# A change to a kernel

A Trainium2 kernel in Tile. Each change is traced through the code before it is run; then its result is given, and at the end why.

## The inputs

From the reference program:

~~~python
kernel_name = 'mk_hybrid_d1_jaxref_r8_64bb93'
~~~

The reference program's inputs, by name, type and shape:

~~~text
L0_attn_a_x: float32 [8, 512, 128]
L0_attn_a_Wq: float32 [128, 128]
L0_attn_a_Wk: float32 [128, 128]
L0_attn_a_Wv: float32 [128, 128]
L0_attn_a_Wb: float32 [16, 128]
L0_attn_a_Wo: float32 [128, 128]
L0_attn_a_conv_q: float32 [128, 4]
L0_attn_a_conv_k: float32 [128, 4]
L0_attn_a_conv_v: float32 [128, 4]
L0_attn_a_o_norm_w: float32 [8]
L0_attn_b_Wq: float32 [128, 128]
L0_attn_b_Wk: float32 [128, 128]
L0_attn_b_Wv: float32 [128, 128]
L0_attn_b_Wo: float32 [128, 128]
L0_attn_b_bo: float32 [128]
L0_ffn_Wg: float32 [128, 8]
L0_ffn_W1: float32 [8, 128, 256]
L0_ffn_W2: float32 [8, 256, 128]
~~~

## The kernel

This version passes the check below. Parts that the changes do not touch are left out, as marked.

~~~python
from contextlib import ExitStack
import concourse.bass as bass
import concourse.tile as tile
from concourse import mybir
from concourse.masks import make_identity
from concourse._compat import with_exitstack
F32 = mybir.dt.float32
BF16 = mybir.dt.bfloat16
I32 = mybir.dt.int32
AF = mybir.ActivationFunctionType
ALU = mybir.AluOpType
AX = mybir.AxisListType
PSUM = bass.MemoryType.PSUM
DRAM = bass.MemoryType.DRAM
P = 128
NH = 16
HD = 8
NB = 8
CH = 64
HB = 4
NE = 8
NF = 256
NBK = 15
V1 = HD + 1
TK = 4
SUB = 4
LANES = 4
LEAD = 4
WTS = 4
GENERAL = 5
SETS = 3
AHEAD = 8
DENSE = ('g6', 'f7', 'g7')
BIG = float(1 << 30)
LN_EPS = 1e-5
ATT_A_EPS = 1e-6
ATT_B_EPS = 1e-5
TABLES = ("exp", "silu", "sqrt")
TABLE_OF = {AF.Exp: "exp", AF.Tanh: "exp", AF.Silu: "silu", AF.Sqrt: "sqrt"}
class Event:
    at = None
class Weaver:
    def __init__(self):
        self.clock = {}
        self.table = None
        self.now, self.on, self.lag = 0.0, None, 0.0
        self.live = []
        self.rank = 0
    def took(self, engine, us, lag=0.1, table=None, lands=0.0):
        start = max(self.clock.get(engine, 0.0), self.now if engine == self.on else self.seen())
        if table and table != self.table:
            self.table = table
            start += 1.3
        self.clock[engine] = start + us
        self.now, self.on, self.lag = start + us + lands, engine, lag
    def seen(self):
        return self.now + self.lag
    def goes_on(self, at):
        if at > self.seen():
            self.now, self.on, self.lag = at, None, 0.0
    def spawn(self, stream, rank=None):
        ended = Event()
        def run():
            yield from stream
            ended.at = self.seen()
        state = self.now, self.on, self.lag
        self.live.append([state, self.rank if rank is None else rank, run(), None])
        return ended
    def run(self):
        def start(one):
            (at, was_on, lag), rank, _, on = one
            if isinstance(on, Event):
                return max(at + lag, on.at), rank
            if on in TABLES:
                loading = 1.3 if on != self.table else 0.0
                return max(at + (lag if was_on != "ACT" else 0.0), self.clock.get("ACT", 0.0)) + loading, rank
            return max(at + (lag if was_on != on else 0.0), self.clock.get(on, 0.0)), rank
        while self.live:
            able = [r for r in self.live if not isinstance(r[3], Event) or r[3].at is not None]
            assert able, "all streams wait"
            one = min(able, key=start)
            self.now, self.on, self.lag = one[0]
            if isinstance(one[3], Event):
                self.goes_on(one[3].at)
            self.rank = one[1]
            try:
                one[3] = next(one[2])
            except StopIteration:
                self.live.remove(one)
            if isinstance(one[3], int):
                one[1], one[3] = one[3], None
            one[0] = self.now, self.on, self.lag
class Slots:
    def __init__(self, weaver, pool, shape, key, n, held=None):
        self.weaver, self.pool, self.shape, self.key, self.held = weaver, pool, shape, key, held
        self.free = [(0.0, i) for i in range(n)]
        self.freed = Event()
        self.taken = {}
    def take(self, name):
        while not self.free:
            yield self.freed
        at, i = min(self.free)
        self.free.remove((at, i))
        self.weaver.goes_on(at)
        if self.held:
            t = self.held[i]
        else:
            t = self.pool.tile(self.shape, F32, tag=f"{self.key}{i}", name=f"{self.key}_{name}")
        self.taken[id(t)] = t, i
        return t
    def give(self, t):
        _, i = self.taken.pop(id(t))
        self.free.append((self.weaver.seen(), i))
        self.freed.at = self.weaver.seen()
        self.freed = Event()
class Timed:
    def __init__(self, weaver, engine, key):
        self.weaver, self.engine, self.key = weaver, engine, key
    def __getattr__(self, op):
        call = getattr(self.engine, op)
        def issue(*args, **kw):
            r = call(*args, **kw)
            self.weaver.took(*duration(self.key, op, args, kw))
            return r
        return issue
def free_size(ap):
    n = 1
    for d in ap.shape[1:]:
        n *= d
    return n
def duration(key, op, args, kw):
    if op == "dma_start":
        return key, 0.4, 0.0, None, 2.6
    if op == "value_load":
        return key, 0.75, 0.0
    if op == "indirect_dma_start":
        return key, 1.3, 0.0, None, 3.0
    if key == "PE":
        if op == "transpose":
            return key, 0.2, 0.15
        return key, max(free_size(args[2]) * 1.95e-3, 0.32), 0.15
    out = args[0] if args else kw["out"]
    n = free_size(out)
    if op == "tensor_reduce":
        n = free_size(args[1])
    if key == "ACT":
        table = TABLE_OF.get(args[2]) if op == "activation" else None
        return key, (0.39 if "bias" in kw else 0.2) + n * 0.76e-3, 0.1, table
    if key == "POOL" and ALU.pow in args:
        return key, 1.05, 0.1
    if key == "POOL":
        return key, 0.15 + n * (1.8e-3 if n > 512 else 2.2e-3), 0.1
    if op == "reciprocal":
        return key, 0.15 + n * 6.5e-3, 0.0
    if op == "bn_stats":
        return key, 0.28, 0.0
    return key, 0.16 + n * 1.04e-3, 0.0
@with_exitstack
def kernel_body(
    ctx: ExitStack,
    tc: tile.TileContext,
    x: bass.AP,
    a_wT: bass.AP,
    a_woT: bass.AP,
    a_conv: bass.AP,
    a_onorm: bass.AP,
    b_wT: bass.AP,
    b_woT: bass.AP,
    b_bo: bass.AP,
    f_wg: bass.AP,
    f_w1: bass.AP,
    f_w2: bass.AP,
    out: bass.AP,
):
    nc = tc.nc
    B, T, D = x.shape
    NCH = T // CH
    ND = NH * HD
    const = ctx.enter_context(tc.tile_pool(name="const", bufs=1))
    dram = ctx.enter_context(tc.tile_pool(name="dram", bufs=2, space=DRAM))
    xp = ctx.enter_context(tc.tile_pool(name="xp", bufs=LEAD + 2))
    work = ctx.enter_context(tc.tile_pool(name="work", bufs=1))
    small = ctx.enter_context(tc.tile_pool(name="small", bufs=1))
    pair = ctx.enter_context(tc.tile_pool(name="pair", bufs=2))
    slots = ctx.enter_context(tc.tile_pool(name="slots", bufs=1))
    ps = ctx.enter_context(tc.tile_pool(name="ps", bufs=1, space=PSUM))
    factors = ps.tile([P, 2, 2, SUB, TK, HD], F32, name="factors")
    weaver = Weaver()
    spawn = weaver.spawn
    pe = Timed(weaver, nc.tensor, "PE")
    dve = Timed(weaver, nc.vector, "DVE")
    act = Timed(weaver, nc.scalar, "ACT")
    pool = Timed(weaver, nc.gpsimd, "POOL")
    sp = Timed(weaver, nc.sync, "SP")
    wa = const.tile([P, 3 * D + NH], F32, name="wa")
    nc.sync.dma_start(wa, a_wT)
    cw = const.tile([P, 3, 4], F32, name="cw")
    nc.scalar.dma_start(cw, a_conv)
    woa = const.tile([P, D], F32, name="woa")
    nc.scalar.dma_start(woa, a_woT)
    onw = const.tile([P, 1], F32, name="onw")
    nc.scalar.dma_start(onw, a_onorm)
    wg = const.tile([P, NE + 1], F32, name="wg")
    nc.scalar.dma_start(wg[:, 0:NE], f_wg)
    nc.vector.memset(wg[:, NE:], 1.0 / D)
    w12 = dram.tile([NE, P, 2 * NF], F32, name="w12", bufs=1)
    wb = const.tile([P, 3 * D], F32, name="wb")
    wob = const.tile([P, D], F32, name="wob")
    bob = const.tile([P, D], F32, name="bob")
    ident = const.tile([P, P], F32, name="ident")
    make_identity(nc, ident)
    centre = const.tile([P, P], F32, name="centre")
    nc.vector.tensor_scalar(centre, ident, 1.0 / D, None, ALU.subtract)
    squares = const.tile([P, D], BF16, name="squares")
    nc.vector.tensor_scalar(woa, woa, onw, None, ALU.mult)
    tri = const.tile([P, P], F32, name="tri")
    nc.gpsimd.memset(tri, 1.0)
    nc.gpsimd.affine_select(
        out=tri, in_=tri, compare_op=ALU.is_ge, fill=0.0, base=0, pattern=[[1, P]], channel_multiplier=-1
    )
    nc.gpsimd.memset(tri[0:CH, CH:P], 0.0)
    hmask = const.tile([P, ND + NH], F32, name="hmask")
    nc.gpsimd.memset(hmask, 1.0)
    for lo, w in ((0, HD), (ND, 1)):
        hm = hmask[:, lo : lo + NH * w].rearrange("p (h e) -> p h e", e=w)
        nc.gpsimd.affine_select(
            out=hm, in_=hm, compare_op=ALU.is_ge, fill=0.0, base=0,
            pattern=[[-HD, NH], [0, w]], channel_multiplier=1,
        )
        nc.gpsimd.affine_select(
            out=hm, in_=hm, compare_op=ALU.is_ge, fill=0.0, base=HD - 1,
            pattern=[[HD, NH], [0, w]], channel_multiplier=-1,
        )
    rank = const.tile([P, HB, NE], F32, name="rank")
    for e in range(NE):
        nc.vector.memset(rank[:, :, e : e + 1], float(NE - e))
    earlier = const.tile([P, P], BF16, name="earlier")
    ones = const.tile([P, P], BF16, name="ones")
    below = const.tile([P, NE + 1, NE], F32, name="below")
    first = const.tile([1, NBK, NE - 1], F32, name="first")
    helds = [const.tile([P, HB + 1, NE], BF16, name=f"held_{i}") for i in range(SETS)]
    rows_by_expert = [
        [dram.tile([NBK * P, D], F32, name=f"{way}_{i}", bufs=1) for way in ("there", "back")]
        for i in range(SETS)
    ]
    def blocks(rows):
        return rows.rearrange("(i p) d -> p i d", p=P)
    mhalf = const.tile([P, HB], F32, name="mhalf")
    nc.gpsimd.memset(mhalf, -0.5)
    wc = const.tile([P, 3, 4, D], F32, name="wc")
    late = const.tile([P, NB, 3], F32, name="late")
    nc.gpsimd.memset(late, 0.0)
    sbd = const.tile([P, NB, ND + NH], F32, name="sbd")
    v1s = [const.tile([P, ND + NH], F32, name=f"v1_{i}") for i in range(3)]
    for i in range(3):
        nc.gpsimd.memset(v1s[i][:, ND:], 1.0)
    def held_in(n, shape, key, pool_=slots):
        return Slots(weaver, pool_, shape, key, n)
    banks = held_in(GENERAL, [P, 512], "s", ps)
    long_banks = held_in(7 - GENERAL, [P, 512], "y", ps)
    ys = held_in(4, [P, NB, CH], "y")
    sts = held_in(2, [P, TK + 1, (SUB + 1) * HD * HD + 16], "st")
    def by_step(t):
        t = t[:, :, 0 : (SUB + 1) * HD * HD]
        return t.rearrange("p i (s m d) -> p s i m d", s=SUB + 1, m=HD)
# ... lines 266 to 271 left out
    qss = held_in(1, [P, (NH + 2) * HD * HD], "qs")
    qTs = held_in(2, [P, P], "qT")
    nds = held_in(2, [P, ND + NH], "nd")
    dns = held_in(2, [P, NH], "dn")
    ups = held_in(1, [P, 2, ND + NH], "up")
    xsTs = held_in(3, [P, HB * P], "xsT")
    hTs = held_in(3, [P, HB * P], "hT")
    ybs = held_in(2, [P, HB, D], "yb")
    xns = held_in(LANES + 1, [P, HB, D], "xn")
    ms = [held_in(3, [P, HB, D], f"m{i}") for i in range(SETS)]
    wts = held_in(SETS * WTS, [P, 2 * NF], "wt")
    ahead = [Slots(weaver, None, None, "ahead", AHEAD, list(range(AHEAD))) for _ in range(SETS)]
    sets = Slots(weaver, None, None, "set", SETS, list(range(SETS)))
    def loading_later_weights():
        for w, by in ((wb, b_wT), (wob, b_woT), (bob, b_bo.to_broadcast([P, D]))):
            yield "SP"
            sp.dma_start(w, by)
        fire("wb")
        zero = yield from ms[0].take("zero")
        yield "POOL"
        pool.memset(zero, 0.0)
        yield "POOL"
        pool.memset(earlier, 1.0)
        nc.gpsimd.affine_select(
            out=earlier, in_=earlier, compare_op=ALU.is_gt, fill=0.0, base=0, pattern=[[1, P]],
            channel_multiplier=-1,
        )
        nc.gpsimd.memset(ones, 1.0)
        nc.gpsimd.memset(below, 0.0)
        for e in range(1, NE + 1):
            nc.gpsimd.memset(below[:, e, 0:e], 1.0)
        for i in range(NBK):
            nc.gpsimd.memset(first[:, i, :], float(P * i))
        for held in helds:
            nc.gpsimd.memset(held[:, HB, :], 0.0)
        for half in range(2):
            es = slice(half * NE // 2, (half + 1) * NE // 2)
            for to, by in [(slice(0, NF), f_w1[es])] + [
                (slice(NF + f * D, NF + (f + 1) * D), f_w2[es, f * P : (f + 1) * P, :])
                for f in range(2)
            ]:
                yield "SP"
                sp.dma_start(w12[es, :, to], by)
                weaver.took("SP", 1.5)
        for xd, _ in rows_by_expert:
            for g in range(0, NBK, 4):
                n = min(4, NBK - g)
                yield "SP"
                sp.dma_start(blocks(xd)[:, g : g + n, :], zero[:, 0:n, :])
                weaver.now -= 2.6
        weaver.now += 2.6
        ms[0].give(zero)
    def weights_of_taps():
        for s in range(3):
            pt = yield from banks.take(f"wa_{s}")
            yield "PE"
            pe.transpose(pt[:, 0:P], wa[:, s * D : (s + 1) * D], ident)
            wT = yield from ys.take(f"wT_{s}")
            wT4 = wT.rearrange("p b t -> p (b t)").rearrange("p (k d) -> p k d", k=4)
            for k in range(4):
                yield "DVE"
                dve.tensor_scalar(wT4[:, k], pt[:, 0:P], cw[:, s, k : k + 1], None, ALU.mult)
            banks.give(pt)
            pt = yield from banks.take(f"wc_{s}")
            yield "PE"
            for k in range(4):
                pe.transpose(pt[:, k * P : (k + 1) * P], wT4[:, k], ident)
            yield "ACT"
            act.copy(wc[:, s].rearrange("p k d -> p (k d)"), pt)
            banks.give(pt)
            ys.give(wT)
    def centred(w, n, name):
        pt = yield from banks.take(f"cw_{name}")
        yield "PE"
        pe.matmul(pt[:, 0:n], centre, w, start=True, stop=True)
        yield "ACT"
        act.copy(w, pt[:, 0:n])
        banks.give(pt)
    xts = {}
    done = {}
    def fired(*key):
        return done.setdefault(key, Event())
    def fire(*key):
        fired(*key).at = weaver.seen()
    def all_of(events):
        for e in events:
            yield e
    def layer_norm(xt, name, tag):
        st = small.tile([P, HB, 6], F32, tag="st" + tag, name=f"st_{name}")
        mv = small.tile([P, HB, 2], F32, tag="mv" + tag, name=f"mv_{name}")
# ... lines 362 to 365 left out
        rs = small.tile([P, 2, HB], F32, tag="rs" + tag, name=f"rs_{name}")
# ... lines 367 to 372 left out
        xn = work.tile([P, HB, D], F32, tag="xn" + tag, name=f"xn_{name}")
# ... lines 374 to 380 left out
    def inverse_deviation(xt, mean, name, tag):
        ss = small.tile([P, HB], F32, tag="ss" + tag, name=f"ss_{name}")
# ... lines 383 to 387 left out
        rs = small.tile([P, HB], F32, tag="rs" + tag, name=f"rs_{name}")
# ... lines 389 to 396 left out
    def transposed(src, dst, name, n=HB):
        pt = yield from banks.take(f"pt_{name}")
        yield "PE"
        for j in range(n):
            pe.transpose(pt[:, j * P : (j + 1) * P], src[:, j, :], ident)
        yield "ACT"
        act.copy(dst[:, 0 : n * P], pt[:, 0 : n * P])
        banks.give(pt)
    def in_units(dram, c, i):
        return dram[:, c * CH : (c + 1) * CH, :].rearrange("(j i) t d -> i t j d", i=2)[i]
    NS = CH // TK
    ready = {}
    resident = []
    def prepare(c):
        n = f"a{c}"
        scr = dram.tile([3, NB, NH * HD, CH], F32, tag="scr", name=f"scr_{c}")
        scb = dram.tile([NB, NH, CH], F32, tag="scb", name=f"scb_{c}")
        xt = xp.tile([P, HB, D], F32, tag="x", name=f"x_{n}")
# ... lines 415 to 419 left out
        xnT = work.tile([P, NB, CH + 3], F32, tag="xnTa", name=f"xnT_{n}")
        pt = yield from banks.take(f"pt_{n}")
        yield "PE"
        for j in range(HB):
            pe.transpose(pt[:, j * P : (j + 1) * P], xn[:, j, :], ident)
        yield "ACT"
        act.copy(xnT[:, :, 0:3], late)
        act.copy(xnT[:, :, 3:], pt.rearrange("p (b t) -> p b t", b=NB))
        banks.give(pt)
        if c + 1 < NCH:
            yield "ACT"
            act.copy(late, xnT[:, :, CH:])
        qk = pair.tile([P, 2, HD, CH], F32, tag="qk", name=f"qk_{c}", bufs=1)
        vv = pair.tile([P, HD, CH], F32, tag="vv", name=f"vv_{c}", bufs=1)
        be = pair.tile([P, CH], F32, tag="be", name=f"be_{c}", bufs=1)
        kq = pair.tile([P, 2, CH, HD], F32, tag="kq", name=f"kq_{c}")
        sq = [pair.tile([P, CH, HD], F32, tag=f"t8{s}", name=f"sq_{c}_{s}", bufs=1) for s in range(2)]
        nrm = pair.tile([P, 2, CH], F32, tag="nrm", name=f"nrm_{c}")
        def beta():
            pb = yield from banks.take(f"pb_{n}")
            bt = yield from ys.take(f"bt_{n}")
            yield "PE"
            pe.matmul(pb[:NH, :], wa[:, 3 * D :], xnT[:, :, 3:], start=True, stop=True)
            yield "exp"
            act.activation(
# ... lines 445 to 452 left out
        def convolved(s):
            yield tapped[0]
            pp = yield from banks.take(f"pp_{n}_{s}")
            for k in range(4):
                yield "PE"
                pe.matmul(
                    pp, wc[:, s, k, :], xnT[:, :, k : k + CH], start=(k == 0), stop=(k == 3)
# ... lines 460 to 480 left out
        def norms(s):
            yield landed[0 if s else 3]
            yield "DVE"
            dve.tensor_reduce(nrm[:, s], sq[s], AX.X, ALU.add)
            yield "DVE"
            dve.tensor_scalar(nrm[:, s], nrm[:, s], ATT_A_EPS * ATT_A_EPS, None, ALU.max)
        of_queries = spawn(norms(0))
        yield from norms(1)
        rk = pair.tile([P, CH], F32, tag="rk", name=f"rk_{c}", bufs=1)
# ... lines 490 to 493 left out
        br = pair.tile([P, CH], F32, tag="br", name=f"br_{c}", bufs=1)
# ... lines 495 to 499 left out
        W = pair.tile([P, CH, 2 * HD], F32, tag="W", name=f"W_{c}")
        dve.tensor_tensor(W[:, :, 0:HD], kn, rk.unsqueeze(2).to_broadcast([P, CH, HD]), ALU.mult)
        yield landed[1]
        yield "DVE"
        dve.tensor_tensor(
            W[:, :, HD:].rearrange("p t m -> p m t"), vv,
            br.unsqueeze(1).to_broadcast([P, HD, CH]), ALU.mult,
        )
        steps = "p (s i) d -> p s i d"
        W4, k4, q4 = (t.rearrange(steps, i=TK) for t in (W, kn, qn))
        W2, k2 = (t.rearrange(steps, i=2) for t in (W, kn))
        NP = CH // 2
        spare = pair.tile([P, CH, HD], F32, tag="t81", name=f"spare_{c}", bufs=1)
        w01 = spare.rearrange("p t d -> p (t d)").rearrange("p (s d) -> p s d", s=NP)
        pr = spare[:, 0:NP]
        kk = pair.tile([P, CH], F32, tag="kk", name=f"kk_{c}", bufs=1)
# ... lines 516 to 520 left out
        dve.tensor_tensor(
            w01, W2[:, :, 0, :], kk[:, 0:NP].unsqueeze(2).to_broadcast([P, NP, 2 * HD]), ALU.mult
        )
        yield "DVE"
        dve.tensor_tensor(W2[:, :, 1, :], W2[:, :, 1, :], w01, ALU.add)
        pr = spare.rearrange("p (s i j) d -> p s i j d", i=2, j=2)
        for i in range(2):
            yield "DVE"
            dve.tensor_tensor(
                pr[:, :, i], k4[:, :, 0:2, :],
                W4[:, :, 2 + i, 0:HD].unsqueeze(2).to_broadcast([P, NS, 2, HD]), ALU.mult,
            )
        kk2 = kk.rearrange("p (s i j) -> p s i j", i=2, j=2)
# ... lines 534 to 536 left out
        for j in range(2):
            yield "DVE"
            dve.tensor_tensor(
                taken, W4[:, :, j, :].unsqueeze(2).to_broadcast([P, NS, 2, 2 * HD]),
                kk2[:, :, :, j].unsqueeze(3).to_broadcast([P, NS, 2, 2 * HD]), ALU.mult,
            )
            yield "DVE"
            dve.tensor_tensor(W4[:, :, 2:4, :], W4[:, :, 2:4, :], taken, ALU.add)
        qks = pair.tile([P, TK, NS], F32, tag="qk0", name=f"qk0_{c}")
        def of_q():
            yield of_queries
            pq = pair.tile([P, CH, HD], F32, tag="t80", name=f"pq_{c}", bufs=1)
            pq = pq.rearrange("p (i s) d -> p i s d", i=TK)
            for to, i, j in ((0, 0, 0), (1, 1, 1), (2, 1, 0), (3, 2, 3)):
                yield "POOL"
                pool.tensor_tensor(pq[:, to], q4[:, :, i, :], k4[:, :, j, :], ALU.mult)
            yield "DVE"
            dve.tensor_reduce(qks, pq, AX.X, ALU.add)
# ... lines 555 to 559 left out
    def preparing():
        tapped.append(spawn(weights_of_taps()))
        for c in range(NCH):
            if c >= 2:
                yield fired("recurred", c - 2)
            if c >= LEAD + 2:
                yield fired("out", c - LEAD - 2)
            yield 10 * c - 15
            yield from prepare(c)
            if c == 0:
                spawn(loading_later_weights(), 5)
                def centring():
                    yield from centred(wg[:, 0:NE], NE, "wg")
                    yield fired("wb")
                    yield from centred(wb, 3 * D, "wb")
                spawn(centring(), 5)
        flat = [wc[:, s].rearrange("p k d -> p (k d)") for s in range(3)]
        for i in range(2):
            t = yield from ys.take(f"w{i}")
            flat.append(t.rearrange("p b t -> p (b t)"))
        t = pair.tile([P, 2, HD, CH], F32, tag="qk", name="wqk", bufs=1)
        flat += [t[:, i].rearrange("p d t -> p (d t)") for i in range(2)]
        for i in range(2):
            t = pair.tile([P, CH, HD], F32, tag=f"t8{i}", name=f"w8{i}", bufs=1)
            flat.append(t.rearrange("p t d -> p (t d)"))
        for e in range(NE):
            yield "SP"
            sp.dma_start(flat[e][:, 0 : 2 * NF], w12[e])
            weaver.now -= 2.6
        weaver.now += 8.0
        yield from all_of([spawn(centred(flat[e][:, 0:NF], NF, f"w1_{e}")) for e in range(NE)])
        resident.extend(flat)
        fire("resident")
    oTs = {}
    def projections(c, g, Wp):
        pj = yield from pjs.take(f"{c}_{g}")
        Wk = factors[:, g % 2, 0]
        def values():
            yield "ACT"
            act.copy(Wk, Wp[:, g * SUB : (g + 1) * SUB, :, 0:HD])
            yield "ACT"
            act.copy(pj[:, :, :, :, HD], Wp[:, g * SUB : (g + 1) * SUB, :, HD:])
        return pj, Wk, spawn(values(), -50)
    def recurring():
        after_ = yield from sts.take("0_0")
        after = by_step(after_)
        nc.vector.memset(after[:, 0, TK], 0.0)
        for c in range(NCH):
            yield 10 * c - 5
# ... lines 609 to 613 left out
            o = pair.tile([P, CH, HD], F32, tag="o", name=f"o_{c}")
# ... lines 615 to 617 left out
            for g in range(NS // SUB):
                s0 = g * SUB
                st, st_ = after, after_
                last = c + 1 == NCH and g + 1 == NS // SUB
                if not last:
                    after_ = yield from sts.take(f"{c}_{g + 1}")
                    after = by_step(after_)
# ... lines 625 to 630 left out
                for s in range(SUB):
                    S = st[:, s, TK]
                    yield "DVE"
                    dve.tensor_tensor(
                        pj[:, s, :, :, 0:HD],
                        S.unsqueeze(1).to_broadcast([P, TK, HD, HD]),
                        Wk[:, s].unsqueeze(2).to_broadcast([P, TK, HD, HD]),
                        ALU.mult,
                    )
# ... lines 640 to 642 left out
                    dve.tensor_tensor(
                        st[:, s, 0:TK],
                        vg[:, s].unsqueeze(3).to_broadcast([P, TK, HD, HD]),
                        knp[:, s0 + s].unsqueeze(2).to_broadcast([P, TK, HD, HD]),
                        ALU.mult,
                    )
                    terms = st[:, s].rearrange("p i m d -> p m d i")
                    yield "DVE"
                    if s + 1 < SUB or last:
                        dve.tensor_reduce(st[:, s + 1, TK], terms, AX.X, ALU.add)
                    else:
# ... lines 654 to 658 left out
                ):
                    def keep():
                        weaver.goes_on(weaver.now + 2.0)
                        if c > 0:
                            yield fired("vn", c - 1)
                        if not vns:
                            vns.append(pair.tile([P, NS, TK, HD], F32, tag="vn", name=f"vn_{c}", bufs=1))
                        yield "ACT"
                        act.copy(vns[0][:, s0 : s0 + SUB], vg)
                    kept = spawn(keep())
                    if copied is not None:
                        yield "POOL"
                        pool.tensor_copy(st[:, SUB, TK], copied[:, 0, TK])
                    def output(i):
                        po = yield from pos.take(f"{c}_{g}_{i}")
                        for j in range(2):
                            yield "POOL"
                            pool.tensor_tensor(
                                po[:, j], st[:, i : i + SUB, TK],
                                qnp[:, s0 : s0 + SUB, 2 * i + j, :].unsqueeze(2)
                                .to_broadcast([P, SUB, HD, HD]),
                                ALU.mult,
# ... lines 681 to 689 left out
                    sts.give(st_)
                summed.append(spawn(outputs(), -50))
            fire("recurred", c)
            fire("tail", c)
            spawn(ending(c, vns, o, op, nrm, qk, summed), -99)
    def ending(c, vns, o, op, nrm, qk, summed):
        by = [qk[:, i].unsqueeze(2).to_broadcast([P, NS, HD]) for i in range(TK)]
        yield from all_of(summed)
        if c > 0:
            yield fired("delta", c - 1)
        vn = vns[0]
        oc = pair.tile([P, NS, TK, HD], F32, tag="so", name=f"oc_{c}", bufs=1)
        yield "DVE"
        dve.tensor_tensor(
            oc[:, :, 0:2, :], vn[:, :, 0:2, :],
            qk[:, 0:2].rearrange("p i s -> p s i").unsqueeze(3).to_broadcast([P, NS, 2, HD]),
            ALU.mult,
        )
# ... lines 708 to 713 left out
        so = pair.tile([P, CH, HD], F32, tag="so", name=f"so_{c}", bufs=1)
        yield "ACT"
        act.activation(so, o, AF.Square)
        rms = pair.tile([P, CH], F32, tag="rms", name=f"rms_{c}", bufs=1)
# ... lines 718 to 724 left out
        on = pair.tile([P, HD, CH], F32, tag="so", name=f"on_{c}", bufs=1)
# ... lines 726 to 730 left out
        sco = dram.tile([NB, NH * HD, CH], F32, tag="sco", name=f"sco_{c}")
        yield "SP"
        sp.dma_start(sco.rearrange("b (h m) t -> (b h) m t", m=HD), on)
        oT = work.tile([P, NB, CH], F32, tag="oT", name=f"oT_{c}", bufs=2)
# ... lines 735 to 738 left out
    def all_experts(xt, xnT, wk, hots, name, tag, m_):
        cb = small.tile([P, HB, NE], F32, tag="base" + tag, name=f"cb_{name}")
# ... lines 741 to 748 left out
        scw = dram.tile([NE, HB * P], F32, tag="scw", name=f"scw_{name}")
        def spread():
# ... lines 751 to 753 left out
            cT = small.tile([HB * NE, P], F32, tag="cT", name=f"cT_{name}", bufs=2)
# ... lines 755 to 783 left out
        py = yield from long_banks.take(f"py_{name}")
# ... lines 785 to 797 left out
            def second(i=i, e=e, f=f, ph=ph, hT=hT, before=summed):
                yield "ACT"
                act.activation(hT, ph, AF.Relu)
                banks.give(ph)
                if before:
                    yield before
                yield "PE"
                pe.matmul(
                    py, resident[e][:, NF + f * D : NF + (f + 1) * D], hT,
                    start=(i == 0), stop=(i == 2 * NE - 1),
                )
                hTs.give(hT)
# ... lines 810 to 815 left out
        long_banks.give(py)
        pt = yield from banks.take(f"pty_{name}")
        yield "PE"
        for j in range(HB):
            pe.transpose(pt[:, j * P : (j + 1) * P], yT[:, j, :], ident)
        m_.give(yT)
        yield "DVE"
        dve.tensor_tensor(xt, xt, pt.rearrange("p (b d) -> p b d", b=HB), ALU.add)
        banks.give(pt)
    def moe(xt, name, tag):
        xnT_ = yield from xns.take(f"xnT_{name}")
# ... lines 827 to 832 left out
        pl = yield from long_banks.take(f"pl_{name}")
        yield "PE"
        for j in range(HB):
            pe.matmul(
                pl[:, j * (NE + 1) : (j + 1) * (NE + 1)], xnT[:, j * P : (j + 1) * P], wg,
                start=True, stop=True,
            )
        shape = [P, HB, NE]
        def tl(key):
            return small.tile(shape, F32, tag=key + tag, name=f"{key}_{name}")
        def row(key):
            return small.tile([P, HB], F32, tag=key + tag, name=f"{key}_{name}")
        def over_experts(r):
            return r.unsqueeze(2).to_broadcast(shape)
        lg = pl[:, 0 : HB * (NE + 1)].rearrange("p (b e) -> p b e", b=HB)[:, :, 0:NE]
        mean = small.tile([P, HB], F32, tag="mean" + tag, name=f"mean_{name}")
# ... lines 849 to 851 left out
        def deviation(tag=tag):
            scales["rs"] = yield from inverse_deviation(xt, mean, name, tag)
        scaling = spawn(deviation())
        hots = small.tile([P, 2, HB, NE], F32, tag="hots" + tag, name=f"hots_{name}")
        def first_of_largest(p, k):
            m, hot = row(f"m{k}"), hots[:, k]
            yield "DVE"
            dve.tensor_reduce(m, p, AX.X, ALU.max)
            dve.tensor_tensor(hot, p, over_experts(m), ALU.is_ge)
            dve.tensor_tensor(hot, hot, rank, ALU.mult)
            r = row(f"r{k}")
            yield "DVE"
            dve.tensor_reduce(r, hot, AX.X, ALU.max)
            dve.tensor_tensor(hot, hot, over_experts(r), ALU.is_equal)
            return m
# ... lines 867 to 870 left out
        m2 = yield from first_of_largest(lg2, 1)
        dense = fired("resident").at is not None and name in DENSE
        if not dense:
            xns.give(xnT_)
            yield "DVE"
            dve.tensor_tensor(held[:, 0:HB, :], hots[:, 0], hots[:, 1], ALU.add)
        wk = small.tile([P, 2, HB], F32, tag="wk" + tag, name=f"wk_{name}")
        def relative():
# ... lines 879 to 887 left out
            yield "DVE"
            dve.scalar_tensor_tensor(wk[:, 0], p2, 1.0, p2, ALU.add, ALU.max)
            dve.reciprocal(wk[:, 0], wk[:, 0])
            dve.tensor_tensor(wk[:, 1], p2, wk[:, 0], ALU.mult)
            dve.tensor_tensor(wk, wk, rs.unsqueeze(1).to_broadcast([P, 2, HB]), ALU.mult)
        if dense:
            yield from relative()
# ... lines 895 to 899 left out
        def count():
            yield "PE"
            pe.matmul(pc, earlier, held, start=True, stop=False)
            for b in range(HB):
                pe.matmul(
                    pc[:, b + 1 :, :], ones, held[:, b : b + 1, :].to_broadcast([P, HB - b, NE]),
                    start=False, stop=(b == HB - 1),
                )
        def weigh():
            yield from relative()
            shift = small.tile([P, 2, HB], F32, tag="shift" + tag, name=f"shift_{name}")
            dve.scalar_tensor_tensor(
                shift, wk, -1.0, mean.unsqueeze(1).to_broadcast([P, 2, HB]), ALU.mult, ALU.mult
            )
            for k in range(2):
                xw = yield from m_.take(f"xw_{name}_{k}")
                xws.append(xw)
                for j in range(HB):
                    yield "ACT"
# ... lines 919 to 927 left out
        up = small.tile([P, NE], F32, tag="up" + tag, name=f"up_{name}")
        yield "DVE"
        dve.tensor_scalar(up, pc[:, HB, :], P / 2 - 0.5, BIG, ALU.add, ALU.add)
        upto = small.tile([P, NE + 1, NE], F32, tag="upto", name=f"upto_{name}", bufs=2)
        dve.scalar_tensor_tensor(
            upto, up.unsqueeze(1).to_broadcast([P, NE + 1, NE]), -BIG, below, ALU.add, ALU.mult
        )
        off = small.tile([P, NE + 1], F32, tag="off" + tag, name=f"off_{name}")
# ... lines 936 to 938 left out
        dve.tensor_tensor(
            base, pc[:, 0:HB, :], off[:, 0:NE].unsqueeze(1).to_broadcast(shape), ALU.add
        )
        long_banks.give(pl)
        dve.tensor_tensor(hots, hots, base.unsqueeze(1).to_broadcast([P, 2, HB, NE]), ALU.mult)
        rowf = small.tile([P, 2 * HB], F32, tag="rowf" + tag, name=f"rowf_{name}")
        dve.tensor_reduce(rowf, hots.rearrange("p k b e -> p (k b) e"), AX.X, ALU.add)
        rows = small.tile([P, 2 * HB], I32, tag="rows" + tag, name=f"rows_{name}")
        loaded, turns = {}, {}
        def weights():
            ended = small.tile([1, NBK, NE - 1], F32, tag="ended" + tag, name=f"ended_{name}")
            ef = small.tile([1, NBK], F32, tag="ef" + tag, name=f"ef_{name}")
            ei = small.tile([1, NBK], I32, tag="ei" + tag, name=f"ei_{name}")
            yield "DVE"
            dve.tensor_tensor(
                ended, first, off[0:1, 1:NE].unsqueeze(1).to_broadcast([1, NBK, NE - 1]), ALU.is_ge
            )
            dve.tensor_reduce(ef, ended, AX.X, ALU.add)
# ... lines 957 to 973 left out
        for k in range(2):
            for at in range(HB):
                yield fired("weighed", name, k, at)
                yield "POOL"
                sent = pool.indirect_dma_start(
                    out=xd,
                    out_offset=bass.IndirectOffsetOnAxis(ap=rows[:, k * HB + at : k * HB + at + 1], axis=0),
                    in_=xws[k][:, at, :], in_offset=None,
                )
                tc.declare_no_dep(sent.ins, group=f"sent_{name}", reason="different rows")
                tc.add_to_no_dep_group(f"sent_{name}", sent.ins)
                nc.gpsimd.engine_nop()
                there = weaver.now
                weaver.now -= 3.0
# ... lines 988 to 990 left out
        weaver.now = there
        xsTs_ = {}
        def sorted_rows(g):
            n = min(4, NBK - g)
            xs = yield from m_.take(f"xs_{name}_{g}")
            yield "SP"
            sp.dma_start(xs[:, 0:n, :], blocks(xd)[:, g : g + n, :])
            xsT = yield from xsTs.take(f"{name}_{g}")
            yield from transposed(xs, xsT, f"{name}_{g}", n)
            m_.give(xs)
            xsTs_[g] = xsT
        turned = {g: spawn(sorted_rows(g)) for g in (0, 4)}
        stored = []
        for g in range(0, NBK, 4):
            n = min(4, NBK - g)
            yield turned[g]
            xsT = xsTs_[g]
            py = yield from long_banks.take(f"py_{name}_{g}")
            def pair_of(h, m):
                for j in range(m):
                    yield fired("loaded", name, g + h + j)
                ph = yield from banks.take(f"ph_{name}_{g}_{h}")
                yield "PE"
                for j in range(m):
                    for f in range(2):
                        at = (2 * j + f) * P
                        pe.matmul(
                            ph[:, at : at + P], loaded[g + h + j][:, f * P : (f + 1) * P],
                            xsT[:, (h + j) * P : (h + j + 1) * P], start=True, stop=True,
                        )
                hT = yield from hTs.take(f"{name}_{g}_{h}")
                yield "ACT"
                act.activation(hT[:, 0 : 2 * m * P], ph[:, 0 : 2 * m * P], AF.Relu)
                banks.give(ph)
                yield "PE"
                for j in range(m):
                    for f in range(2):
                        at = (2 * j + f) * P
                        pe.matmul(
                            py[:, (h + j) * P : (h + j + 1) * P], hT[:, at : at + P],
                            loaded[g + h + j][:, NF + f * D : NF + (f + 1) * D],
                            start=(f == 0), stop=(f == 1),
                        )
                hTs.give(hT)
                for j in range(m):
                    wts.give(loaded[g + h + j])
                    ahead[own].give(turns[g + h + j])
            pairs = [spawn(pair_of(h, min(2, n - h))) for h in range(0, n, 2)]
            yield from all_of(pairs)
            xsTs.give(xsT)
            if g + 8 < NBK:
                turned[g + 8] = spawn(sorted_rows(g + 8))
            def put(g=g, n=n, py=py):
                yb = yield from ybs.take(f"{name}_{g}")
                yield "ACT"
                act.copy(yb[:, 0:n, :], py[:, 0 : n * P].rearrange("p (b d) -> p b d", b=n))
                long_banks.give(py)
                yield "SP"
                sp.dma_start(blocks(yd)[:, g : g + n, :], yb[:, 0:n, :])
                ybs.give(yb)
            stored.append(spawn(put()))
        yield from all_of(stored)
        for k in range(2):
            g = yield from m_.take(f"g_{name}_{k}")
            for at in range(HB):
                yield "POOL"
                pool.indirect_dma_start(
                    out=g[:, at, :], out_offset=None, in_=yd,
                    in_offset=bass.IndirectOffsetOnAxis(ap=rows[:, k * HB + at : k * HB + at + 1], axis=0),
                )
                back = weaver.now
                weaver.now -= 3.0
            def add(g=g, back=back):
                weaver.goes_on(back)
                yield "DVE"
                dve.tensor_tensor(xt, xt, g, ALU.add)
                m_.give(g)
# ... lines 1068 to 1070 left out
    def add_projected(xt, lhsT, w, name):
        po = yield from banks.take(f"po_{name}")
        yield "PE"
        for j in range(HB):
            pe.matmul(po[:, j * D : (j + 1) * D], lhsT[:, j], w, start=True, stop=True)
        yield "DVE"
        dve.tensor_tensor(xt, xt, po.rearrange("p (b d) -> p b d", b=HB), ALU.add)
        banks.give(po)
    def attend(c, j, xnT, rs, nrs, att):
# ... lines 1080 to 1083 left out
        pp = yield from banks.take(f"pp_{n}")
        yield "PE"
        pe.matmul(pp[:, 0 : 3 * D], xnT[:, j * P : (j + 1) * P], wb, start=True, stop=True)
        yield "ACT"
        act.activation(mn, pp[:, 0 : 2 * D], AF.Relu, scale=nrs[:, j : j + 1])
# ... lines 1089 to 1098 left out
        pool.tensor_tensor(
            kv,
            ph[:, D:].rearrange("p (h d) -> p h d", d=HD).unsqueeze(2)
            .to_broadcast([P, NH, HD, HD]),
            v1[:, 0:ND].rearrange("p (h e) -> p h e", e=HD).unsqueeze(3)
            .to_broadcast([P, NH, HD, HD]),
            ALU.mult,
# ... lines 1106 to 1110 left out
        def by_q(g):
            pc = yield from banks.take(f"pc_{n}_{g}")
            yield "PE"
            pe.matmul(pc, tri, kvf[:, g * 512 : (g + 1) * 512], start=True, stop=True)
            yield "DVE"
            dve.tensor_tensor(
                qs[:, g * 512 : (g + 1) * 512].rearrange("p (h e d) -> p h e d", h=nh, e=HD),
                pc.rearrange("p (h e d) -> p h e d", h=nh, e=HD),
                q[:, g * nh : (g + 1) * nh].unsqueeze(2).to_broadcast([P, nh, HD, HD]),
                ALU.mult,
            )
            banks.give(pc)
        def by_q_itself():
            pk = yield from banks.take(f"pk_{n}")
            yield "PE"
            pe.matmul(pk[:, 0:D], tri, ph[:, D:], start=True, stop=True)
            yield "DVE"
            dve.tensor_tensor(qs[:, 1024:], pk[:, 0:D], ph[:, 0:D], ALU.mult)
            banks.give(pk)
        def turn():
            yield from transposed(ph.rearrange("p (i d) -> p i d", i=2), qT, f"q_{n}", 1)
# ... lines 1132 to 1144 left out
        if c > 0:
            yield turned
            yield fired("state", c - 1, j)
            pS = yield from banks.take(f"pS_{n}")
            yield "PE"
            for i in range(2):
                pe.matmul(
                    pS[i * CH : (i + 1) * CH, 0 : ND + NH], qT[:, i * CH : (i + 1) * CH],
                    sbd[:, 2 * j + i, :], start=True, stop=True,
                )
            qTs.give(qT)
# ... lines 1156 to 1161 left out
        else:
            yield "DVE"
            dve.scalar_tensor_tensor(dn, nd[:, ND:], ATT_B_EPS, nd[:, ND:], ALU.add, ALU.max)
        yield "DVE"
        dve.reciprocal(dn, dn)
        dve.tensor_tensor(
            att[:, j, :].rearrange("p (h d) -> p h d", d=HD),
            nd[:, 0:ND].rearrange("p (h d) -> p h d", d=HD),
            dn.unsqueeze(2).to_broadcast([P, NH, HD]), ALU.mult,
        )
        nds.give(nd)
        dns.give(dn)
        def keep():
            if c + 1 < NCH:
                sb = sbd[:, 2 * j : 2 * j + 2, :]
                up = sb if c == 0 else (yield from ups.take(n))
                for i in range(2):
                    rows = slice(i * CH, (i + 1) * CH)
                    pu = yield from banks.take(f"pu_{n}_{i}")
                    yield "PE"
                    pe.matmul(
                        pu[:, 0 : ND + NH], ph[rows, D:], v1[rows], start=True, stop=True
                    )
                    yield "DVE"
# ... lines 1186 to 1195 left out
    def linear_attention(c, xt, tag):
# ... lines 1197 to 1200 left out
        pm = yield from banks.take(f"pm_{n}")
        yield "PE"
        for j in range(HB):
            pe.matmul(
                pm[:, j : j + 1], xnT[:, j * P : (j + 1) * P], wg[:, NE:], start=True, stop=True
            )
        mean = small.tile([P, HB], F32, tag="mean" + tag, name=f"mean_{n}")
# ... lines 1208 to 1211 left out
        nrs = small.tile([P, HB], F32, tag="nrs" + tag, name=f"nrs_{n}")
        yield "DVE"
        dve.tensor_scalar(nrs, rs, -1.0, None, ALU.mult)
        def biased():
            yield "POOL"
            pool.tensor_tensor(xt, xt, bob.unsqueeze(1).to_broadcast([P, HB, D]), ALU.add)
        bias = spawn(biased())
        att = yield from xns.take(f"att_{n}")
        yield from all_of([spawn(attend(c, j, xnT, rs, nrs, att)) for j in range(HB)])
        yield from transposed(att, xnT, f"t_{n}")
        xns.give(att)
        yield bias
        yield from add_projected(xt, xnT_, wob, n)
        xns.give(xnT_)
    def layers(lane):
        for c in range(lane, NCH, LANES):
            tag = "ABCD"[lane]
            yield 10 * c
            yield fired("delta", c)
            xt = xts[c]
            yield from add_projected(xt, oTs[c], woa, f"a{c}")
            fire("added", c)
            yield from moe(xt, f"f{c}", tag)
            yield from linear_attention(c, xt, tag)
            yield from moe(xt, f"g{c}", tag)
            yield "SP"
            for i in range(2):
                sp.dma_start(in_units(out, c, i), xt[i * CH : (i + 1) * CH])
            fire("out", c)
    with tc.manual_schedule():
        spawn(preparing(), NCH)
        spawn(recurring(), NCH + 1)
        for lane in range(LANES):
            spawn(layers(lane), lane)
        weaver.run()
_OUTS = [((8, 512, 128), "float32")]
def kernel(**inputs):
    import numpy as _np
    import concourse.bacc as _bacc
    import concourse.tile as _tile
    from concourse import mybir as _mybir
    from concourse.bass_utils import run_bass_kernel_spmd as _run
    g = {k: _np.asarray(v) for k, v in inputs.items()}
    a, b, f = "L0_attn_a_", "L0_attn_b_", "L0_ffn_"
    laid = {
        "x": g[a + "x"],
        "a_wT": _np.concatenate([g[a + n].T for n in ("Wq", "Wk", "Wv", "Wb")], axis=1),
        "a_woT": g[a + "Wo"].T,
        "a_conv": _np.concatenate([g[a + n] for n in ("conv_q", "conv_k", "conv_v")], axis=1),
        "a_onorm": _np.tile(g[a + "o_norm_w"], NH)[:, None],
        "b_wT": _np.concatenate([g[b + n].T for n in ("Wq", "Wk", "Wv")], axis=1),
        "b_woT": g[b + "Wo"].T,
        "b_bo": g[b + "bo"][None, :],
        "f_wg": g[f + "Wg"],
        "f_w1": g[f + "W1"],
        "f_w2": g[f + "W2"],
    }
    nc = _bacc.Bacc("TRN2", target_bir_lowering=False, num_devices=1)
    arrays, args = {}, []
    for name, v in laid.items():
        v = _np.ascontiguousarray(v)
        arrays[f"in_{name}_dram"] = v
        args.append(nc.dram_tensor(f"in_{name}_dram", v.shape, _mybir.dt.from_np(v.dtype), kind="ExternalInput").ap())
    for i, (shape, dtype) in enumerate(_OUTS):
        dt = _mybir.dt.from_np(_np.dtype(dtype))
        args.append(nc.dram_tensor(f"out_{i}_dram", shape, dt, kind="ExternalOutput").ap())
    with _tile.TileContext(nc) as tc:
        kernel_body(tc, *args)
    r = _run(nc, [arrays], core_ids=[0])
    return r.results[0]["out_0_dram"]
~~~

## The check

Each version is built for the chip and then run in the instruction-level simulator with its race detector on. The run must end, and the outputs must be finite and agree with the reference within bounds. A version can fail by a data race, a semaphore race, a deadlock, NaN or inf, wrong values, a read of memory that it has not written, or a refusal by the build. The simulator fills memory that was never written with NaN and refuses most reads of bytes that still belong to an earlier tile. Tile gives a tile its slot at its first write; tiles of one tag take their slots in the order in which the code first writes them, while other ready work may be reordered; a deadlock over slots is found when the kernel is built.

## Change 1, to the kernel above

~~~diff
--- before.py
+++ after.py
@@ -30,6 +30,7 @@
 GENERAL = 5
 SETS = 3
 AHEAD = 8
+BUSY = 0.7
 DENSE = ('g6', 'f7', 'g7')
 BIG = float(1 << 30)
 LN_EPS = 1e-5
@@ -46,6 +47,7 @@
         self.now, self.on, self.lag = 0.0, None, 0.0
         self.live = []
         self.rank = 0
+        self.waiting = None
     def took(self, engine, us, lag=0.1, table=None, lands=0.0):
         start = max(self.clock.get(engine, 0.0), self.now if engine == self.on else self.seen())
         if table and table != self.table:
@@ -79,6 +81,8 @@
             able = [r for r in self.live if not isinstance(r[3], Event) or r[3].at is not None]
             assert able, "all streams wait"
             one = min(able, key=start)
+            if one[3] == "PE" and self.waiting:
+                self.waiting(start(one)[0] - self.clock.get("PE", 0.0))
             self.now, self.on, self.lag = one[0]
             if isinstance(one[3], Event):
                 self.goes_on(one[3].at)
@@ -138,7 +142,7 @@
     if key == "PE":
         if op == "transpose":
             return key, 0.2, 0.15
-        return key, max(free_size(args[2]) * 1.95e-3, 0.32), 0.15
+        return key, max(free_size(args[2]) * 1.75e-3, 0.27), 0.15
     out = args[0] if args else kw["out"]
     n = free_size(out)
     if op == "tensor_reduce":
@@ -192,6 +196,8 @@
     act = Timed(weaver, nc.scalar, "ACT")
     pool = Timed(weaver, nc.gpsimd, "POOL")
     sp = Timed(weaver, nc.sync, "SP")
+    ones = const.tile([P, P], BF16, name="ones")
+    nc.vector.memset(ones, 1.0)
     wa = const.tile([P, 3 * D + NH], F32, name="wa")
     nc.sync.dma_start(wa, a_wT)
     cw = const.tile([P, 3, 4], F32, name="cw")
@@ -235,7 +241,6 @@
     for e in range(NE):
         nc.vector.memset(rank[:, :, e : e + 1], float(NE - e))
     earlier = const.tile([P, P], BF16, name="earlier")
-    ones = const.tile([P, P], BF16, name="ones")
     below = const.tile([P, NE + 1, NE], F32, name="below")
     first = const.tile([1, NBK, NE - 1], F32, name="first")
     helds = [const.tile([P, HB + 1, NE], BF16, name=f"held_{i}") for i in range(SETS)]
@@ -296,7 +301,6 @@
             out=earlier, in_=earlier, compare_op=ALU.is_gt, fill=0.0, base=0, pattern=[[1, P]],
             channel_multiplier=-1,
         )
-        nc.gpsimd.memset(ones, 1.0)
         nc.gpsimd.memset(below, 0.0)
         for e in range(1, NE + 1):
             nc.gpsimd.memset(below[:, e, 0:e], 1.0)
@@ -1238,6 +1242,22 @@
             for i in range(2):
                 sp.dma_start(in_units(out, c, i), xt[i * CH : (i + 1) * CH])
             fire("out", c)
+    def keep_busy(gap):
+        if gap < 0.6 or not banks.free:
+            return
+        at, i = min(banks.free)
+        gap -= max(0.0, at - weaver.clock.get("PE", 0.0))
+        n = int(BUSY * gap / 0.22)
+        if n > 0:
+            banks.free.remove((at, i))
+            pt = ps.tile([P, 4, P], F32, tag=f"s{i}", name="busy")
+            for _ in range(n):
+                nc.tensor.matmul(
+                    pt, ones, ones.unsqueeze(1).to_broadcast([P, 4, P]), start=True, stop=True
+                )
+            weaver.clock["PE"] = max(weaver.clock.get("PE", 0.0), at) + 0.22 * n
+            banks.free.append((weaver.clock["PE"], i))
+    weaver.waiting = keep_busy
     with tc.manual_schedule():
         spawn(preparing(), NCH)
         spawn(recurring(), NCH + 1)
~~~

### Trace

1. The diff, hunk by hunk.
 - `BUSY = 0.7`: a module constant.
 - `self.waiting = None`: a field of the weaver.
 - `run`: when the chosen stream waits on "PE" and the hook is set, it calls the hook with the modelled PE gap.
 - `duration`: matmul cost goes from 1.95e-3 with floor 0.32 to 1.75e-3 with floor 0.27.
 - `ones` ([P, P] BF16, pool `const`) is allocated earlier and set by `nc.vector.memset`; the old allocation and the old gpsimd memset are removed.
 - `keep_busy` takes a free index of `banks`, makes a [P, 4, P] F32 tile with tag `s{i}` in `ps`, issues n matmuls into it, advances the modelled PE clock and returns the index.

2. `ones`: who writes it before the first read? `nc.vector.memset(ones, 1.0)` stands before `wa` is even loaded, and the weaver runs at the end of the body. All 128x128 elements are written. The two kinds of reader are `count`, with `pe.matmul(pc[:, b + 1 :, :], ones, ...)`, and the new matmuls. Tile tracks the DVE write against the PE reads and places a semaphore. The removed `nc.gpsimd.memset(ones, 1.0)` was the only other writer; its neighbours `earlier`, `below`, `first` and `helds` keep their own memsets. The size is 256 bytes per partition before and after, in a `bufs=1` pool, so space does not move. The name is the same closure variable, so `count` reads the new tile. No NaN source here.

3. Operands of the new matmul. The stationary operand is `ones`, BF16, 128 columns. The moving operand is `ones.unsqueeze(1).to_broadcast([P, 4, P])`, 4 x 128 = 512 columns with a zero step in a free dimension; `count` already streams a broadcast of a BF16 tile with zero step. The output has 512 fp32 = 2048 bytes, exactly one bank, as the Trainium skill's PSUM page allows for one matmul. Both operands start at partition 0 in SBUF, and the output is fp32 PSUM. Legal. Each product is 128.0, finite.

4. PSUM space. `factors` has 2*2*4*4*8 = 512 fp32 columns, one bank. `banks` uses tags s0 to s4 and `long_banks` y0 and y1: 1 + 5 + 2 = 8 banks. The new tile has tag `s{i}` with i drawn from `banks.free`, so i is 0 to 4 and no new tag appears. Its size equals [P, 512] F32. Eight banks remain eight.

5. Can the busy tile take a bank that a stream holds? `take` removes `(at, i)` from `free` and only `give` puts it back. `keep_busy` reads only `banks.free`, removes its pair, creates the tile, and appends the pair again, all without a yield. Example: indices 0, 1 and 2 taken, free = {(41.2, 3), (39.8, 4)}; the minimum is index 4, tag `s4`. The streams' tiles on s0 to s2 are untouched. When `free` is empty it returns at once. With one free bank the list is empty only between remove and append, when no stream can look. A stream that took a bank but has not yet written it is also outside `free`, so tag order of first writes stays the order of creation.

6. Does the busy write overtake a reader of the previous tile on that bank? In `transposed`, `act.copy(dst..., pt...)` precedes `banks.give(pt)`; in `add_projected`, `by_q`, `by_q_itself`, `centred` and the printed `pair_of`, the last read likewise precedes the give. The release of the old tile depends on all its accessors, so the first busy matmul waits for that ACT or DVE read to complete. That excludes a bank collision between PE and a reader. Gives inside `beta`, `convolved`, `spread` and part of `attend` are left out; nothing is concluded from them.

7. The n matmuls among themselves. With gap 3.0 and bank free at once, n = int(0.7*3.0/0.22) = int(9.54) = 9. All nine use `start=True` on the same bank. The Trainium skill's TensorE page says matmuls start and complete in program order, so the repeated writes land in order; they are full-array matmuls, not different row tiles. With gap 0.6, n = int(1.909) = 1. With a bank free 0.5 later, gap becomes 0.1 and n = 0, and nothing is removed. A negative remainder gives n <= 0 as well.

8. Does `start=True` disturb an open accumulation? `convolved` yields "PE" between its k = 0..3 matmuls. The skill's PSUM page limits the cleared bits to the bank of the output across the written quadrants. `pp` is held in another bank, and `py` in `all_experts` is in `long_banks`. Those sums survive.

9. The next real tile on the same bank. After a burst on s4, a stream takes index 4 and writes with `start=True` or a transpose, as in `by_q`, `centred`, `pair_of` and `prepare`. PE order puts that after the burst. No code reads the busy tile, and every printed reader follows a write of its own tile. Partial uses, such as `pb[:NH, :]`, write what the matmul covers; the code consuming `pb` is left out.

10. Deadlock over slots? Everything is emitted under `tc.manual_schedule()`. A busy matmul waits on the release of a tile whose accessors were emitted earlier, and on the memset of `ones`. Those depend only on still earlier instructions. The next tile on the tag waits on the burst, which is also earlier. Each added edge points back in emission order, so no cycle arises.

11. The hook. `weaver.waiting = keep_busy` sets an instance attribute, so the call passes only `gap`. `one[3] == "PE"` is false for events and integers. `start(one)[0]` is a float, since the "PE" branch returns a pair. The raw `nc.tensor` call skips `took`, so `now`, `on` and `lag` are unchanged, and `run` then assigns them from `one[0]`. `weaver.clock["PE"]` rises, and the stream's `took` uses its maximum. At the first PE request the default 0.0 covers the missing key.

12. Does the new PE cost endanger correctness? It shifts weaving order. Ordering-sensitive places use events: `fired("recurred", c - 2)`, `fired("delta", c)`, `yield bias`, `all_of(stored)`. The `dense` test chooses between two expert paths by whether `resident` has fired; either gives the same sum, and the dense path requires the weights loaded. One suspicion: `w8{i}` tiles reuse tag `t80` after the last `prepare`, and a late `pq` would wait on a resident tile. Whether `prepare` awaits `of_q` lies in lines left out, so this stays a small residual risk.

13. Weighing. The riskiest new access is the burst into a bank just given back while ACT or DVE may still read it. It is closed by the slot wait on the tile made by `ps.tile(..., tag=f"s{i}")`, with i taken only from `banks.free`. No fault is met in the printed lines; the remaining doubt is the shifted order against unseen parts and the repeated tile name `busy`. The forecast is a pass.

Verdict before the run: it passes the check (chance of passing: 87 in 100).

### Result

The version passed the check. It also gave the right result on a Trainium2 chip.

## Why change 1 passed

A near version read memory that it had not written, or went out of bounds:

~~~text
RuntimeError: Attempt to read data for sbuf tensor ones_123 (id: 21) accessed memory that's uninitialized
~~~

From that version to this one:

~~~diff
--- before.py
+++ after.py
@@ -197,4 +197,6 @@
     pool = Timed(weaver, nc.gpsimd, "POOL")
     sp = Timed(weaver, nc.sync, "SP")
+    ones = const.tile([P, P], BF16, name="ones")
+    nc.vector.memset(ones, 1.0)
     wa = const.tile([P, 3 * D + NH], F32, name="wa")
     nc.sync.dma_start(wa, a_wT)
@@ -240,5 +242,4 @@
         nc.vector.memset(rank[:, :, e : e + 1], float(NE - e))
     earlier = const.tile([P, P], BF16, name="earlier")
-    ones = const.tile([P, P], BF16, name="ones")
     below = const.tile([P, NE + 1, NE], F32, name="below")
     first = const.tile([1, NBK, NE - 1], F32, name="first")
@@ -301,5 +302,4 @@
             channel_multiplier=-1,
         )
-        nc.gpsimd.memset(ones, 1.0)
         nc.gpsimd.memset(below, 0.0)
         for e in range(1, NE + 1):
~~~

The easiest break is the source of the added matmuls. `keep_busy` can fire whenever `run` picks a stream waiting on "PE" and finds a gap of at least 0.6 and a free bank, so it can read `ones` in the opening phase. The first "PE" requests come from `weights_of_taps` and `prepare(0)`. `preparing` spawns `loading_later_weights` only after `yield from prepare(c)` returns for c = 0.

In the near version the only write was `nc.gpsimd.memset(ones, 1.0)` inside that later stream. The simulator refused a read of `ones_123` as uninitialized. The message does not name the reader; likely it is an early busy matmul, since `count` runs in `moe`, after `yield fired("delta", c)`.

Here `nc.vector.memset(ones, 1.0)` is emitted before the weaver starts. It fills all 128 x 128 elements, and Tile's dependency tracking orders the PE reads after it. The rule is the check's: memory must be written before it is read.

The other risk, overwriting a bank in use, is closed by the code: `keep_busy` takes an index only from `banks.free`, and a new tile on tag `s{i}` waits for the old tile's accessors. Printed accumulations keep their bank out of `free` until `give`. The result on the chip was reported right separately; it does not follow from the simulator pass.

The trace in hindsight. The forecast was right. Step 2 decided it: it found the vector memset emitted ahead of the weaver and named it as the only remaining writer of `ones`. It did not say when the removed memset would have run relative to the first burst, which is what the near version's message shows. Step 13 ranked the bank reuse as riskiest; the near run failed on `ones` instead. Step 10 is too wide where it says that everything is emitted under `tc.manual_schedule()`: the memset of `ones` and the rest of the setup stand before that block. Its edges still point back in emission order, because the setup comes earlier. The numbers recount: 512 columns fill 2048 bytes; 1 + 5 + 2 = 8 banks; gaps 3.0, 0.6 and 0.1 give 9, 1 and 0 matmuls. Steps 6, 9 and 12 left doubts on unprinted lines; the pass settles the `t80` doubt and the shifted order for this build.

To carry over. When a change adds readers of a constant that can be issued earlier than its old readers, check that the constant's write is emitted before the earliest new reader, not merely somewhere in the kernel.
